# A change to a kernel

A Trainium2 kernel in Tile for eight cores. Each change is traced through the code before it is run; then its result is given, and at the end why.

## The inputs

From the reference program:

~~~python
kernel_name = 'mk_decoder_preln_d1_seqx_r8_41138e'
~~~

The reference program's inputs, by name, type and shape, before any split over the cores:

~~~text
x: bfloat16 [32, 64, 512]
ctx_1024: bfloat16 [32, 64, 128]
mask_SxS2_ff0: bfloat16 [64, 64]
L0_attn_in_proj_w: bfloat16 [18560, 512]
L0_attn_conv_w: bfloat16 [10240, 1, 4]
L0_attn_conv_b: bfloat16 [10240]
L0_attn_dt_bias: bfloat16 [128]
L0_attn_A_log: bfloat16 [128]
L0_attn_D: bfloat16 [128]
L0_attn_norm_w: bfloat16 [8192]
L0_attn_out_w: bfloat16 [512, 8192]
L0_ffn_A: bfloat16 [4, 16, 512]
L0_ffn_B: bfloat16 [4, 512, 16]
L0_ffn_Wr: bfloat16 [4, 512]
~~~

## The kernel

This version passes the check below.

~~~python
import concourse.bass as bass
from concourse import mybir
from concourse.masks import make_identity
AF = mybir.ActivationFunctionType
ALU = mybir.AluOpType
AX = mybir.AxisListType
BF = mybir.dt.bfloat16
F32 = mybir.dt.float32
CORES = ("core_a", "core_b", "hbm")
GROUPS = [list(range(8))]
EPS = 1e-5
def input_shard_spec():
    return {
        "x": (CORES, None, None),
        "ctx_1024": (CORES, None, None),
        "L0_attn_dt_bias": (CORES,),
        "L0_attn_A_log": (CORES,),
        "L0_attn_D": (CORES,),
        "L0_attn_norm_w": (CORES,),
        "L0_attn_out_w": (None, CORES),
    }
def kernel(tc, ins, outs):
    nc = tc.nc
    out = outs[0]
    x_in = ins["x"]
    w_in = ins["L0_attn_in_proj_w"]
    cw_in = ins["L0_attn_conv_w"]
    cb_in = ins["L0_attn_conv_b"]
    V, S, G, T = nc.vector, nc.scalar, nc.gpsimd, nc.tensor
    from contextlib import ExitStack
    with ExitStack() as es:
        cst = es.enter_context(tc.sbuf_pool(name="cst", bufs=1))
        wk = es.enter_context(tc.sbuf_pool(name="wk", bufs=2))
        prt = es.enter_context(tc.sbuf_pool(name="prt", bufs=1))
        raw_es = ExitStack()
        raw = raw_es.enter_context(tc.sbuf_pool(name="raw", bufs=1))
        pp = es.enter_context(tc.psum_pool(name="pp", bufs=2))
        def psA(shape, dt=F32, name="psA"):
            return pp.tile(shape, dt, tag="A", bufs=2, name=name)
        def psS(shape, dt=F32, name="psS"):
            return pp.tile(shape, dt, tag="S", bufs=2, name=name)
        x_raw = cst.tile([128, 2, 512], BF, name="x_raw")
        for q in range(2):
            (nc.sync if q == 0 else nc.scalar).dma_start(out=x_raw[:, q, :], in_=x_in[2 * q:2 * q + 2, :, :].rearrange("s t c -> (s t) c"))
        pid = nc.sync.partition_id()
        w_raw = raw.tile([128, 18, 512], BF, name="w_raw")
        part0 = prt.tile([128, 8, 512], BF, name="part0")
        wdt_raw = part0[0:16, 0, :]
        cw = cst.tile([128, 10, 4], BF, name="cw")
        cbBC = cst.tile([128, 2], BF, name="cbBC")
        ow_raw = w_raw[:, 8:16, :].rearrange("p (k a) h -> p k (a h)", a=2)
        nc.sync.dma_start(out=w_raw[:, 16, :], in_=w_in[bass.ds(pid * 128 + 16384, 128), :])
        nc.sync.dma_start(out=w_raw[:, 17, :], in_=w_in[bass.ds(pid * 128 + 17408, 128), :])
        wx = w_in[bass.ds(pid * 1024 + 8192, 1024), :].rearrange("(c p) h -> p c h", p=128)
        wz = w_in[bass.ds(pid * 1024, 1024), :].rearrange("(c p) h -> p c h", p=128)
        nc.sync.dma_start(out=w_raw[:, 8:12, :], in_=wx[:, 0:4, :])
        nc.sync.dma_start(out=wdt_raw, in_=w_in[bass.ds(pid * 16 + 18432, 16), :])
        nc.sync.dma_start(out=cw[:, 8, :], in_=cw_in[bass.ds(pid * 128 + 8192, 128), :, :].rearrange("p o k -> p (o k)"))
        nc.sync.dma_start(out=cw[:, 9, :], in_=cw_in[bass.ds(pid * 128 + 9216, 128), :, :].rearrange("p o k -> p (o k)"))
        nc.sync.dma_start(out=cbBC[:, 0:1], in_=cb_in[bass.ds(pid * 128 + 8192, 128)].unsqueeze(1))
        nc.sync.dma_start(out=cbBC[:, 1:2], in_=cb_in[bass.ds(pid * 128 + 9216, 128)].unsqueeze(1))
        cbx = cst.tile([128, 8, 64], BF, name="cbx")
        V.memset(cbx[:], 0.0)
        dtb = cst.tile([128, 16], BF, name="dtb")
        alog = cst.tile([128, 16], BF, name="alog")
        dsk = cst.tile([128, 8], BF, name="dsk")
        for t_, nm in ((alog, "L0_attn_A_log"), (dtb, "L0_attn_dt_bias")):
            S.dma_start(out=t_[:], in_=ins[nm][:].unsqueeze(0).broadcast_to([128, 16]))
        for hh in range(2):
            S.dma_start(out=dsk[64 * hh:64 * hh + 64, :], in_=ins["L0_attn_D"][8 * hh:8 * hh + 8].unsqueeze(0).broadcast_to([64, 8]))
        nw = cst.tile([128, 8], BF, name="nw")
        cbT = cst.tile([128, 8], BF, name="cbT")
        ctxr = cst.tile([128, 4, 128], BF, name="ctxr")
        msk = cst.tile([128, 64], BF, name="msk")
        fa = cst.tile([68, 512], BF, name="fa")
        fb = cst.tile([128, 4, 4, 16], BF, name="fb")
        ident = cst.tile([128, 128], BF, name="ident")
        make_identity(nc, ident[:])
        mhalf = cst.tile([128, 1], F32, name="mhalf")
        pmh = cst.tile([128, 2], F32, name="pmh")
        G.memset(pmh[:, 0:1], -0.5)
        G.memset(pmh[:, 1:2], 0.5)
        G.memset(mhalf[:], -0.5)
        trig = cst.tile([128, 128], BF, name="trig")
        G.memset(trig[:], 1.0)
        G.affine_select(out=trig[:], in_=trig[:], pattern=[[-1, 128]], compare_op=ALU.is_gt, fill=0.0, base=0, channel_multiplier=1)
        G.memset(trig[64:128, 0:64], 0.0)
        tri = cst.tile([128, 64], BF, name="tri")
        G.memset(tri[:], 1.0)
        for r in range(2):
            G.affine_select(out=tri[64 * r:64 * r + 64, :], in_=tri[64 * r:64 * r + 64, :], pattern=[[1, 64]],
                            compare_op=ALU.is_ge, fill=0.0, base=0, channel_multiplier=-1)
        onez = cst.tile([128, 64], BF, name="onez")
        G.memset(onez[:], 0.0)
        for r in range(2):
            G.memset(onez[64 * r:64 * r + 1, :], 1.0)
        XP, BP = [], []
        for b in range(2):
            t_ = cst.tile([128, 8, 8, 67], BF, name=f"xp{b}")
            G.memset(t_[:, :, :, 0:3], 0.0)
            XP.append(t_)
            t2 = cst.tile([128, 2, 8, 67], BF, name=f"bp{b}")
            G.memset(t2[:, :, :, 0:3], 0.0)
            BP.append(t2)
        es.enter_context(tc.manual_schedule(engines={mybir.EngineType.PE, mybir.EngineType.Activation, mybir.EngineType.DVE, mybir.EngineType.SP}))
        Aneg = cst.tile([128, 16], F32, name="Aneg")
        dum = cst.tile([128, 1], F32, name="dum")
        def ln_stats(src, n=128, st=None):
            mv = wk.tile([n, 2], F32, tag="ln_mv", name="ln_mv")
            rs = wk.tile([n, 1], F32, tag="ln_rs", name="ln_rs")
            if st is None:
                st = wk.tile([n, 6], F32, tag="ln_st", name="ln_st")
                V.bn_stats(st[:], src)
            V.bn_aggr(mv[:], st[:])
            V.tensor_scalar(rs[:], mv[:, 1:2], EPS, None, op0=ALU.add)
            G.tensor_tensor(rs[:], rs[:], mhalf[0:n, :], op=ALU.pow)
            return mv, rs
        def ln_apply(src, dst, mv, rs):
            V.tensor_scalar(dst, src, mv[:, 0:1], rs[:, 0:1], op0=ALU.subtract, op1=ALU.mult)
        xn = [part0[:, 1, :], w_raw[:, 16, :]]
        snd = [part0[:, 2, :].rearrange("p (a k t) -> p a k t", a=2, t=64), w_raw[:, 17, :].rearrange("p (a k t) -> p a k t", a=2, t=64)]
        xT = [cst.tile([128, 8, 4, 64], BF, name=f"xT{q}") for q in range(4)]
        S.activation(dum[:], mhalf[:], AF.Exp)
        S.activation(Aneg[:], alog[:], AF.Exp)
        S.activation(dum[:], mhalf[:], AF.Softplus)
        WT = cst.tile([128, 4, 18, 128], BF, name="WT")
        WdT = cst.tile([128, 4, 16], BF, name="WdT")
        npr = [0]
        def warm0(n, w, mov):
            wt = psA([64, 512], F32, name="wt")
            for _ in range(n):
                T.matmul(wt[:], w, mov, start=True, stop=True)
        warm0(8, cbx[:, 0, :], cbx[:].rearrange("p c d -> p (c d)"))
        def wprep(c):
            tp = pp.tile([128, 4, 128], BF, tag=("S", "E")[npr[0] // 2 % 2], bufs=2, name="tp")
            for k in range(4):
                T.transpose(tp[:, k, :], w_raw[:, c, 128 * k:128 * k + 128], ident[:])
            if npr[0] % 2:
                S.copy(WT[:, :, c, :], tp[:])
            else:
                V.tensor_copy(WT[:, :, c, :], tp[:])
            npr[0] += 1
        def ln_own(pc):
            ln_apply(x_raw[:, pc, :], xn[pc], *ln_stats(x_raw[:, pc, :]))
        def send_own(pc):
            tp = psA([128, 4, 128], BF, name="tp")
            for k in range(4):
                T.transpose(tp[:, k, :], xn[pc][:, 128 * k:128 * k + 128], ident[:])
            for hf in range(2):
                V.tensor_copy(snd[pc][:, hf], tp[:, :, 64 * hf:64 * hf + 64])
            if pc == 0:
                V.memset(w_raw[0:1, 12:16, 0:1], 0.0)
            with tc.collective(replica_groups=GROUPS, shared_outs=[xT[2 * pc][:], xT[2 * pc + 1][:]], sems=2) as cc:
                inc = [cc.remote_dma_broadcast_einops(
                    xT[2 * pc + hf][:].rearrange("p r k t -> p r (k t)"), snd[pc][:, hf].rearrange("p k t -> p (k t)"),
                    remote_sem=cc.sems[hf], repeat="R p c -> S p R c") for hf in range(2)]
                for hf in range(2):
                    cc.wait_inc(cc.sems[hf], inc[hf], acquire=[xT[2 * pc + hf][:]])
        ln_own(0)
        send_own(0)
        st_own1 = ln_stats(x_raw[:, 1, :])
        nc.sync.dma_start(out=w_raw[:, 12:16, :], in_=wx[:, 4:8, :])
        nc.sync.dma_start(out=cw[:, 0:8, :], in_=cw_in[bass.ds(pid * 1024, 1024), :, :].rearrange("(c p) o k -> p c (o k)", p=128))
        for r in range(2):
            nc.sync.dma_start(out=cbx[64 * r:64 * r + 1, :, :],
                              in_=cb_in[bass.ds(pid * 1024, 1024)].rearrange("(c r d) -> r c d", r=2, d=64)[r:r + 1])
        nc.sync.dma_start(out=cbT[:], in_=cb_in[bass.ds(pid * 1024, 1024)].rearrange("(c p) -> p c", p=128))
        nc.sync.dma_start(out=w_raw[:, 0:8, :], in_=wz)
        nc.sync.dma_start(out=nw[:], in_=ins["L0_attn_norm_w"][:].rearrange("(c p) -> p c", p=128))
        I2 = cst.tile([128, 64], BF, name="I2")
        V.tensor_tensor(I2[:], ident[:, 0:64], ident[:, 64:128], op=ALU.add)
        I4 = cst.tile([128, 32], BF, name="I4")
        V.tensor_tensor(I4[:], I2[:, 0:32], I2[:, 32:64], op=ALU.add)
        V.tensor_scalar(Aneg[:], Aneg[:], -1.0, None, op0=ALU.mult)
        wprep(16)
        wprep(17)
        warm0(4, ident[:, 0:64], w_raw[:, 16, :])
        wprep(8)
        wprep(9)
        wprep(10)
        tp = psA([128, 4, 16], BF, name="tpd")
        for k in range(4):
            T.transpose(tp[:, k, :], part0[0:16, 0, 128 * k:128 * k + 128], ident[0:16, 0:16])
        V.tensor_copy(WdT[:], tp[:])
        dts = [cst.tile([128, 8, 2, 8], F32, name=f"dt2{pc}") for pc in range(2)]
        dAs = [cst.tile([128, 8, 16], BF, name=f"dA{pc}") for pc in range(2)]
        def dtcalc(pc):
            pd = psS([128, 8, 16], F32, name="pd")
            for t in range(8):
                if t == 4:
                    yield
                for k in range(4):
                    for a in range(2):
                        T.matmul(pd[64 * a:64 * a + 64, t, :], xT[2 * pc + t // 4][:, 2 * (t % 4) + a, k, :], WdT[:, k, :],
                                 start=(k == 0), stop=(k == 3), skip_group_check=True)
            v = wk.tile([128, 8, 16], F32, name="dtv", bufs=1)
            V.tensor_tensor(v[:], pd[:], dtb[:].unsqueeze(1).broadcast_to([128, 8, 16]), op=ALU.add)
            dt = wk.tile([128, 8, 16], F32, name="dt", bufs=1)
            S.activation(dt[:], v[:], AF.Softplus)
            if pc == 0:
                S.activation(dum[:], mhalf[:], AF.Exp)
            if pc == 0:
                for r in range(2):
                    V.memset(ctxr[64 * r:64 * r + 1, :, 0:1], 0.0)
            if pc == 1:
                yield
            V.tensor_tensor(dAs[pc][:], dt[:], Aneg[:].unsqueeze(1).broadcast_to([128, 8, 16]), op=ALU.mult)
            for hh, s in ((0, 0), (0, 1), (1, 0), (1, 1)):
                if True:
                    nc.sync.dma_start(out=dts[pc][64 * hh:64 * hh + 64, :, s, :], in_=dt[64 * s:64 * s + 64, :, 8 * hh:8 * hh + 8])
        cwf = cst.tile([128, 2, 4], F32, name="cwf")
        V.tensor_copy(cwf[:], cw[:, 8:10, :])
        cbf = cst.tile([128, 2], F32, name="cbf")
        DI = cst.tile([128, 8, 64], BF, name="DI")
        G.tensor_tensor(DI[:], I2[:].unsqueeze(1).broadcast_to([128, 8, 64]),
                        dsk[:].unsqueeze(2).broadcast_to([128, 8, 64]), op=ALU.mult)
        dgx = cst.tile([128, 4, 8, 64], BF, name="dgx")
        for k in range(4):
            G.tensor_tensor(dgx[:, k], I2[:].unsqueeze(1).broadcast_to([128, 8, 64]),
                            cw[:, 0:8, k].unsqueeze(2).broadcast_to([128, 8, 64]), op=ALU.mult)
        triE = cst.tile([128, 64, 8], BF, name="triE")
        V.tensor_copy(triE[:], tri[:].unsqueeze(2).broadcast_to([128, 64, 8]))
        OWT = cst.tile([128, 8, 4, 128], BF, name="OWT")
        nwf = cst.tile([128, 8], F32, name="nwf")
        cwx = cst.tile([128, 8, 4], F32, name="cwx")
        cbTf = cst.tile([128, 8], F32, name="cbTf")
        NOFF = (2, 4, 3, 3)
        UP = [cst.tile([128, (6, 8)[b], 8, 64], BF, name=f"up{b}") for b in range(2)]
        def owprep():
            for c in range(8):
                tp = psS([128, 4, 128], BF, name="tp")
                for k in range(4):
                    T.transpose(tp[:, k, :], ow_raw[:, k, 128 * c:128 * c + 128], ident[:])
                S.activation(OWT[:, c], tp[:], AF.Copy, scale=nwf[:, c:c + 1])
                yield
        bd = cst.tile([128, 4], BF, name="bd")
        msk4d = cst.tile([128, 64], BF, name="msk4d")
        kT = w_raw[:, 4:6, :].rearrange("p a (b t) -> p (a b) t", t=64)
        Kb = cst.tile([128, 16, 4, 64], BF, name="Kb")
        Vb = cst.tile([128, 32, 2, 17], BF, name="Vb")
        fAT = cst.tile([128, 4, 68], BF, name="fAT")
        fBT = cst.tile([64, 4, 128], BF, name="fBT")
        crep = w_raw[0:64, 0:4, :].rearrange("p a (b c d) -> p (a b) c d", c=4, d=16)
        nident = cst.tile([128, 128], BF, name="nident")
        ones = raw.tile([128, 128], BF, name="ones")
        nsA = cst.tile([128, 68], F32, name="nsA")
        def attn_consts():
            V.tensor_scalar(nident[:], ident[:], -1.0, None, op0=ALU.mult)
            V.memset(ones[:], 1.0)
            for r in range(2):
                G.memset(bd[64 * r:64 * r + 64, :], 1.0)
                G.affine_select(out=bd[64 * r:64 * r + 64, :], in_=bd[64 * r:64 * r + 64, :], pattern=[[-16, 4]], compare_op=ALU.is_ge, fill=0.0, base=0, channel_multiplier=1)
                G.affine_select(out=bd[64 * r:64 * r + 64, :], in_=bd[64 * r:64 * r + 64, :], pattern=[[16, 4]], compare_op=ALU.is_ge, fill=0.0, base=15, channel_multiplier=-1)
            V.memset(Vb[:], 0.0)
            for r in range(2):
                G.tensor_copy(Vb[64 * r:64 * r + 64, :, r, 0:16], ctxr[64 * r:64 * r + 64].rearrange("p s (g d) -> p (s g) d", d=16))
                G.memset(Vb[64 * r:64 * r + 64, :, r, 16:17], 1.0)
            V.tensor_scalar(msk4d[:], msk[:], 4.0, None, op0=ALU.mult)
            yield
            crepf = w_raw[0:64, 0:4, :].rearrange("p a h -> p (a h)")
            for s in range(4):
                tp = psS([128, 4, 64], F32, name="tpk")
                for ct in range(4):
                    o_ = (s * 4 + ct) * 128
                    T.matmul(tp[:, ct, :], crepf[:, o_:o_ + 128], ident[0:64, 0:64], start=True, stop=True)
                V.tensor_copy(kT[:, 4 * s:4 * s + 4, :], tp[:])
                G.tensor_tensor(Kb[:, 4 * s:4 * s + 4], kT[:, 4 * s:4 * s + 4, :].unsqueeze(2).broadcast_to([128, 4, 4, 64]),
                                bd[:].unsqueeze(1).unsqueeze(3).broadcast_to([128, 4, 4, 64]), op=ALU.mult)
                yield
            tp = psS([128, 4, 68], BF, name="tpf")
            for k in range(4):
                T.transpose(tp[:, k, :], fa[:, 128 * k:128 * k + 128], ident[0:68, 0:68])
            V.tensor_copy(fAT[:], tp[:])
            yield
            tp = psS([64, 4, 128], BF, name="tpf2")
            for k in range(4):
                T.transpose(tp[:, k, :], fb[:, k].rearrange("p e r -> p (e r)"), ident[:])
            V.tensor_scalar(fBT[:], tp[:], 2.0, None, op0=ALU.mult)
            tp = psS([128, 68], F32, name="tps")
            for k in range(4):
                T.matmul(tp[:], ones[:], fAT[:, k, :], start=(k == 0), stop=(k == 3))
            V.tensor_scalar(nsA[:], tp[:], -1.0, None, op0=ALU.mult)
            yield
        part = [part0, None]
        ev = [None, None]
        partA, recv = [None], [None]
        class Q:
            pass
        def mkq(qi):
            q = Q()
            q.pc, q.hf = qi // 2, qi % 2
            q.rhs = lambda k: xT[qi][:, :, k, :]
            q.xp, q.bp, q.up = XP[qi % 2], BP[qi % 2], UP[qi % 2]
            q.noff = NOFF[qi]
            q.t0 = (0, 0, 0, 0) if qi else (1, 2)
            q.qi = qi
            q.dt = dts[q.pc][:, 4 * q.hf:4 * q.hf + 4]
            q.dA = dAs[q.pc][:, 4 * q.hf:4 * q.hf + 4]
            q.bc = wk.tile([128, 2, 512], BF, name="bc")
            q.sz = wk.tile([128, 8, 512], BF, name="sz", bufs=1)
            q.xs = wk.tile([128, 4, 1024], BF, name="xs", bufs=1)
            q.L = [None] * 4
            q.cv = [None] * 4
            q.rh = [None] * 4
            q.odd = lambda t: t % 2 == 1
            q.py = [None] * 4
            q.ycv = ((1, 3), (1, 3), (1,), ())[qi]
            q.xac = [None] * 8
            q.g = [None] * 4
            return q
        def inproj(q, c):
            ps = psA([128, 512], F32, name="pin")
            for k in range(4):
                T.matmul(ps[:], WT[:, k, c, :], q.rhs(k), start=(k == 0), stop=(k == 3))
            return ps
        def do_bc(q, b):
            ps = inproj(q, 16 + b)
            S.copy(q.bp[:, b, :, 3:67], ps[:].rearrange("p (s t) -> p s t", t=64))
        def bcconv(q):
            q.ac = [wk.tile([128, 8, 64], F32, name="bcac", bufs=2) for _ in range(2)]
            for b in range(2):
                ac = q.ac[b]
                V.tensor_scalar(ac[:], q.bp[:, b, :, 0:64], cwf[:, b, 0:1], None, op0=ALU.mult)
                yield
                for k in range(1, 4):
                    V.scalar_tensor_tensor(ac[:], q.bp[:, b, :, k:k + 64], cwf[:, b, k:k + 1], ac[:], op0=ALU.mult, op1=ALU.add)
                    yield
        def do_bcsilu(q):
            for b in range(2):
                S.activation(q.bc[:, b, :], q.ac[b][:].rearrange("p s t -> p (s t)"), AF.Silu, bias=cbf[:, b:b + 1])
        def do_x(q, c, v=False, dx=False):
            dx = dx or q.qi == 0
            ps = inproj(q, 8 + c)
            (V.tensor_copy if v else S.copy)(q.xp[:, c, :, 3:67], ps[:].rearrange("p (s t) -> p s t", t=64))
            if c % 4 < q.noff:
                if not dx:
                    ac = q.xac[c] = wk.tile([128, 8, 64], F32, name="xac", bufs=3)
                    S.activation(ac[:], ps[:].rearrange("p (s t) -> p s t", t=64), AF.Identity, bias=cbTf[:, c:c + 1], scale=cwx[:, c, 3:4])
        def xconv(q, c):
            xadd(q, c)
            b = 2 * q.t0[c % 4]
            for k in range(3):
                dst = q.up[:, 2 * (c % 4) + c // 4, b:] if k == 2 else q.xac[c][:, b:]
                V.scalar_tensor_tensor(dst, q.xp[:, c, b:, k:k + 64], cwx[:, c, k:k + 1], q.xac[c][:, b:], op0=ALU.mult, op1=ALU.add)
                yield
        def xadd(q, c):
            if q.xac[c] is None:
                ac = q.xac[c] = wk.tile([128, 8, 64], F32, name="xac", bufs=3)
                V.tensor_scalar(ac[:, 2 * q.t0[c % 4]:], q.xp[:, c, 2 * q.t0[c % 4]:, 3:67], cwx[:, c, 3:4], cbTf[:, c:c + 1], op0=ALU.mult, op1=ALU.add)
        def do_z(q, c):
            ps = inproj(q, c)
            S.activation(q.sz[:, c, :], ps[:], AF.Silu)
        def do_rh(q, t):
            rh = wk.tile([128, 2, 64, 8], BF, name="rh", bufs=4)
            (G if q.qi % 2 else V).tensor_tensor(rh[:], triE[:].unsqueeze(1).broadcast_to([128, 2, 64, 8]), q.dA[:, t].rearrange("p (a h) -> p a h", a=2).unsqueeze(2).broadcast_to([128, 2, 64, 8]), op=ALU.mult)
            q.rh[t] = rh
        def do_e(q, t):
            rh = q.rh[t]
            cv = t == 0 or (q.qi == 0 and t == 3)
            e1 = q.qi == 0 and t == 1
            L = wk.tile([128, 2, 8, 64], BF, name="L", bufs=6)
            pe = [pp.tile([128, 64, 8], F32, tag=(f"cv{s}" if cv else "E" if t == 2 or e1 else "S"), bufs=(1 if cv else 2), name="pe") for s in range(2)]
            for hh in range(2):
                for s in range(2):
                    sl = slice(64 * s, 64 * s + 64)
                    T.matmul(pe[s][64 * hh:64 * hh + 64], trig[sl, sl], rh[sl, hh], start=True, stop=True, skip_group_check=True)
            for s in range(2):
                S.activation(L[:, s], pe[s][:].rearrange("p i h -> p h i"), AF.Exp)
            q.L[t] = L
        def do_ldt(q, t):
            L = q.L[t]
            G.tensor_tensor(L[:], L[:], q.dt[:, t].unsqueeze(3).broadcast_to([128, 2, 8, 64]), op=ALU.mult)
        def do_cb(q, t):
            pcb = psS([128, 2, 64], F32, name="pcb")
            for s in range(2):
                o_ = t * 128 + s * 64
                for hh in range(2):
                    T.matmul(pcb[64 * hh:64 * hh + 64, s, :], q.bc[:, 0, o_:o_ + 64], q.bc[:, 1, o_:o_ + 64], start=True, stop=True, skip_group_check=True)
            cbm = wk.tile([128, 2, 64], BF, name="cbm")
            V.tensor_tensor(cbm[:], pcb[:], tri[:].unsqueeze(1).broadcast_to([128, 2, 64]), op=ALU.mult)
            L = q.L[t]
            V.tensor_tensor(L[:], L[:], cbm[:].unsqueeze(2).broadcast_to([128, 2, 8, 64]), op=ALU.mult)
            (V if q.qi == 3 and t == 3 else G).tensor_tensor(L[:], L[:], DI[:].unsqueeze(1).broadcast_to([128, 2, 8, 64]), op=ALU.add)
        def do_conv(q, t, s):
            noff = sum(t >= v for v in q.t0[:q.noff])
            if s == 0:
                q.cv[t] = [pp.tile([128, 512], F32, tag=(f"cv{r}" if q.odd(t) else "E"), bufs=(1 if q.odd(t) else 2), name=f"cv{r}") for r in range(2)]
                for c, s_ in [(c, s_) for s_ in range(2) for c in range(noff)]:
                    for r in range(2):
                        for hh in range(2):
                            o_ = 256 * s_ + 64 * c
                            T.matmul(q.cv[t][r][64 * hh:64 * hh + 64, o_:o_ + 64], q.up[64 * r:64 * r + 64, 2 * c + hh, 2 * t + s_, :],
                                     I2[64 * r:64 * r + 64, :], start=True, stop=True, skip_group_check=True)
                for hh in range(2 if noff < 4 else 0):
                    for r in range(2):
                        T.matmul(q.cv[t][r][64 * hh:64 * hh + 64, :].rearrange("p (s c d) -> p s c d", s=2, d=64)[:, :, noff:], onez[64 * r:64 * r + 64, :],
                                 cbx[64 * r:64 * r + 64, 4 * hh + noff:4 * hh + 4, :].unsqueeze(1).broadcast_to([64, 2, 4 - noff, 64]),
                                 start=True, stop=False, skip_group_check=True)
            pc_ = q.cv[t]
            for c in range(noff, 4):
                for k in range(4):
                    for r in range(2):
                        for hh in range(2):
                            o_ = 256 * s + 64 * c
                            T.matmul(pc_[r][64 * hh:64 * hh + 64, o_:o_ + 64],
                                     q.xp[64 * r:64 * r + 64, 4 * hh + c, 2 * t + s, k:k + 64],
                                     dgx[64 * r:64 * r + 64, k, 4 * hh + c, :], start=False, stop=(k == 3), skip_group_check=True)
            if s == 1:
                for r in range(2):
                    S.activation(q.xs[:, t].rearrange("p (c r d) -> p r c d", r=2, d=64)[:, r],
                                 pc_[r][:].rearrange("p (c d) -> p c d", d=64), AF.Silu)
        def do_y(q, t, gate=True):
            cvt = t in q.ycv
            py = q.py[t] = [pp.tile([128, 4, 128], F32, tag=(f"cv{hh}" if cvt else "S" if q.qi == 3 and t == 1 else "E"), bufs=(1 if cvt else 2), name="py") for hh in range(2)]
            L = q.L[t]
            for s in range(2):
                for c in range(4):
                    for hh in range(2):
                        for r in range(2):
                            sl = slice(64 * hh, 64 * hh + 64)
                            o_ = ((s * 4 + c) * 2 + r) * 64
                            T.matmul(py[hh][64 * r:64 * r + 64, c, 64 * s:64 * s + 64], q.xs[sl, t, o_:o_ + 64], L[sl, s, 2 * c + r, :],
                                     start=True, stop=True, skip_group_check=True)
            if gate:
                do_g(q, t)
        def do_g(q, t):
            py = q.py[t]
            g = wk.tile([128, 8, 128], BF, name="g")
            o_ = t * 128
            for hh in range(2):
                V.tensor_tensor(g[:, 4 * hh:4 * hh + 4, :], py[hh][:], q.sz[:, 4 * hh:4 * hh + 4, o_:o_ + 128], op=ALU.mult)
            q.g[t] = g
        def out_gen(q, t, pgt="S"):
            g = q.g[t]
            pg = pp.tile([128, 32], F32, tag=pgt, bufs=(1 if pgt == "cv0" else 2), name="pg")
            for c in range(8):
                for j in range(4):
                    T.matmul(pg[32 * j:32 * j + 32, :], g[:, c, 32 * j:32 * j + 32], g[:, c, 32 * j:32 * j + 32],
                             start=(c == 0), stop=(c == 7), tile_position=(0, 32 * j), skip_group_check=True)
            dsc = wk.tile([128, 32], BF, name="dsc")
            ss = wk.tile([128, 1], F32, name="ss")
            V.scalar_tensor_tensor(dsc[:], pg[:], 1.0, I4[:], op0=ALU.mult, op1=ALU.mult, accum_out=ss[:])
            V.tensor_scalar(ss[:], ss[:], 1.0 / 1024, EPS, op0=ALU.mult, op1=ALU.add)
            G.tensor_tensor(ss[:], ss[:], mhalf[:], op=ALU.pow)
            yield
            sp = q.pc == 1 and q.hf == 1 and t == 3
            po = [psA([128, 512], F32, name="po")]
            if sp:
                po.append(psS([128, 256], F32, name="po"))
            for h in range(len(po)):
                for c in range(8):
                    if sp:
                        T.matmul(po[h][:, 0:256], g[:, c, :], OWT[:, c].rearrange("p k m -> p (k m)")[:, 256 * h:256 * h + 256], start=(c == 0), stop=(c == 7))
                    else:
                        T.matmul(po[h][:], g[:, c, :], OWT[:, c].rearrange("p k m -> p (k m)"), start=(c == 0), stop=(c == 7))
                    if c == 3 and h == 0:
                        yield
            yield
            if q.pc == 0 or q.hf == 0:
                for a in range(2):
                    S.activation(part[q.pc][64 * q.hf:64 * q.hf + 64, 2 * t + a, :], po[0][64 * a:64 * a + 64, :], AF.Copy, scale=ss[64 * a:64 * a + 64, 0:1])
            else:
                for h in range(2):
                    for a in range(2):
                        src = po[h][64 * a:64 * a + 64, 0:256] if sp else po[0][64 * a:64 * a + 64, 256 * h:256 * h + 256]
                        dst = partA[0][64 * h:64 * h + 64, 2 * t + a, :]
                        if t == 2:
                            V.tensor_scalar(dst, src, ss[64 * a:64 * a + 64, 0:1], None, op0=ALU.mult)
                        else:
                            S.activation(dst, src, AF.Copy, scale=ss[64 * a:64 * a + 64, 0:1])
            yield
        def do_out(q, t):
            for _ in out_gen(q, t, "S" if t else "cv0" if q.ycv else "E"):
                pass
        reds = [None, None]
        def rscat(pc, sl=slice(0, 128)):
            if reds[pc] is None:
                reds[pc] = wk.tile([128, 512], BF, name="red", bufs=2)
            red = reds[pc][sl]
            src = part[pc][sl]
            with tc.collective(replica_groups=GROUPS, shared_outs=[red], shared_ins=[src], sems=1) as cc:
                inc = cc.remote_dma_broadcast_einops(red, src, remote_sem=cc.sems[0],
                                                     reduce="R p S c -> S p c", op=ALU.add)
                cc.wait_inc(cc.sems[0], inc, acquire=[red], acquire_for_writing=[src])
        WARM = [3, 5, 2]
        def warm(n):
            if n:
                wt = psS([128, 512], F32, name="wt")
            for _ in range(n):
                T.matmul(wt[:], ident[:], OWT[:, 0].rearrange("p k m -> p (k m)"), start=True, stop=True)
        def tail(pc, last):
            red = reds[pc]
            x1 = wk.tile([128, 512], F32, name="x1", bufs=1)
            if not last:
                V.tensor_tensor(x1[:], red[:], x_raw[:, pc, :], op=ALU.add)
            else:
                px = [pp.tile([128, 256], F32, tag="E", bufs=2, name="px") for _ in range(2)]
                for h in range(2):
                    cs = slice(256 * h, 256 * h + 256)
                    T.matmul(px[h][:], ident[:], x_raw[:, 1, cs], start=True, stop=False, skip_group_check=True)
                    T.matmul(px[h][0:64], ident[0:64, 0:64], red[0:64, cs], start=False, stop=True, skip_group_check=True)
                warm(WARM[0])
                for h in range(2):
                    for R in range(8):
                        hl = slice(64 * h, 64 * h + 64)
                        T.matmul(px[h][64:128], ident[hl, hl], recv[0][hl, R, :], start=False, stop=(R == 7), skip_group_check=True)
                warm(WARM[1])
            qn = wk.tile([128, 512], BF, name="qn", bufs=1)
            scl = wk.tile([128, 2], F32, name="scl", bufs=1)
            if not last:
                st = ln_stats(x1[:])
                ln_apply(x1[:], qn[:], *st)
            else:
                st = wk.tile([128, 2, 6], F32, name="st1", bufs=1)
                mv = wk.tile([128, 2], F32, tag="ln_mv", name="ln_mv")
                for h in range(2):
                    V.bn_stats(st[:, h, :], px[h][:])
                V.bn_aggr(mv[:], st[:])
                for h in range(2):
                    V.tensor_scalar(qn[:, 256 * h:256 * h + 256], px[h][:], mv[:, 0:1], None, op0=ALU.subtract)
                V.tensor_scalar(scl[:], mv[:, 1:2].broadcast_to([128, 2]), EPS, None, op0=ALU.add)
                for h in range(2):
                    S.copy(x1[:, 256 * h:256 * h + 256], px[h][:])
                G.tensor_tensor(scl[:], scl[:], pmh[:], op=ALU.pow)
                istd = wk.tile([128, 128], BF, name="istd", bufs=1)
            x2 = wk.tile([128, 512], F32, name="x2", bufs=1)
            x2b = wk.tile([128, 512], BF, name="x2b", bufs=1)
            st2 = wk.tile([128, 2, 6], F32, name="st2", bufs=1)
            t72 = wk.tile([128, 72], F32, name="t72", bufs=1)
            V.memset(t72[:, 68:72], -1e30)
            yield
            tq = psS([128, 4, 128], BF, name="tq")
            for k in range(4):
                T.transpose(tq[:, k, :], qn[:, 128 * k:128 * k + 128], ident[:])
            qT = wk.tile([128, 4, 128], BF, name="qT", bufs=1)
            (V.tensor_copy if last else S.copy)(qT[:], tq[:])
            if last:
                warm(WARM[2])
                V.tensor_scalar(istd[:], ident[:], scl[:, 1:2], None, op0=ALU.mult)
                V.tensor_scalar(scl[:, 0:1], scl[:, 0:1], 0.25, None, op0=ALU.mult)
            yield
            scp, prs, pTs, pv = [None] * 4, [None] * 4, [None] * 4, [None] * 2
            def sc_one(ct):
                ps = [psS([128, 4, 64], name=f"sc{r}") for r in range(2)]
                for r in range(2):
                    T.matmul(ps[r][:], ident[:], msk4d[:].unsqueeze(1).broadcast_to([128, 4, 64]), start=True, stop=False, skip_group_check=True)
                for s in range(2):
                    for r in range(2):
                        sl = slice(64 * s, 64 * s + 64)
                        T.matmul(ps[r][sl], qT[64 * r:64 * r + 64, ct, sl], Kb[64 * r:64 * r + 64, (2 * pc + s) * 4 + ct], start=False, stop=False, skip_group_check=True)
                mx = wk.tile([128, 8], BF, name="mx")
                for r in range(2):
                    V.tensor_reduce(mx[:, 4 * r:4 * r + 4], ps[r][:], axis=AX.X, op=ALU.max)
                scp[ct] = (ps, mx)
            def sub_one(ct):
                ps, mx = scp[ct]
                pr = wk.tile([128, 512], BF, name="pr")
                for r in range(2):
                    T.matmul(ps[r][:], nident[:], mx[:, 4 * r:4 * r + 4].unsqueeze(2).broadcast_to([128, 4, 64]), start=False, stop=True, skip_group_check=True)
                for r in range(2):
                    S.activation(pr[:, 256 * r:256 * r + 256], ps[r][:].rearrange("p h t -> p (h t)"), AF.Exp, scale=0.25)
                prs[ct] = pr
            def sc(ct):
                if not last:
                    return sc_one(ct)
                tags, nb = (("S", "S"), 2) if not last or ct == 2 else (("E", "E"), 2) if ct == 1 else (("cv0", "cv1"), 1)
                ps = [pp.tile([128, 4, 64], F32, tag=tags[r], bufs=nb, name=f"sc{r}") for r in range(2)]
                def msk_mm(start, stop):
                    for r in range(2):
                        T.matmul(ps[r][:], istd[:], msk4d[:].unsqueeze(1).broadcast_to([128, 4, 64]), start=start, stop=stop, skip_group_check=True)
                for s in range(2):
                    for r in range(2):
                        sl = slice(64 * s, 64 * s + 64)
                        T.matmul(ps[r][sl], qT[64 * r:64 * r + 64, ct, sl], Kb[64 * r:64 * r + 64, (2 * pc + s) * 4 + ct], start=True, stop=False, skip_group_check=True)
                msk_mm(False, False)
                mx = wk.tile([128, 8], BF, name="mx")
                for r in range(2):
                    V.tensor_reduce(mx[:, 4 * r:4 * r + 4], ps[r][:], axis=AX.X, op=ALU.max)
                scp[ct] = (ps, mx)
            def sub(ct):
                if not last:
                    return sub_one(ct)
                ps, mx = scp[ct]
                pr = wk.tile([128, 512], BF, name="pr")
                for r in range(2):
                    T.matmul(ps[r][:], nident[:], mx[:, 4 * r:4 * r + 4].unsqueeze(2).broadcast_to([128, 4, 64]), start=False, stop=True, skip_group_check=True)
                for r in range(2):
                    S.activation(pr[:, 256 * r:256 * r + 256], ps[r][:].rearrange("p h t -> p (h t)"), AF.Exp, scale=scl[:, 0:1])
                prs[ct] = pr
            def tr(ct):
                tpp = psA([128, 4, 128], BF, name="tpp")
                for j in range(4):
                    T.transpose(tpp[:, j, :], prs[ct][:, 128 * j:128 * j + 128], ident[:])
                pT = wk.tile([128, 4, 128], BF, name="pT")
                (S.copy if not last or ct >= 2 else V.tensor_copy)(pT[:], tpp[:])
                pTs[ct] = pT
            def av(ct):
                if ct % 2 == 0:
                    pv[ct // 2] = pp.tile([128, 16, 17], F32, tag="E", bufs=2, name="pv") if last else pp.tile([128, 16, 17], F32, tag="cv1", bufs=1, name="pv")
                for j in range(4):
                    hp = (ct % 2) * 4 + j
                    gidx = 2 * ct + j // 2
                    for s in range(2):
                        T.matmul(pv[ct // 2][64 * s:64 * s + 64, 2 * hp:2 * hp + 2, :], pTs[ct][:, j, 64 * s:64 * s + 64],
                                 Vb[:, (2 * pc + s) * 8 + gidx], start=True, stop=True, skip_group_check=True)
            rcs, obs = [None] * 2, [None] * 2
            def n1(b):
                rc = wk.tile([128, 16], F32, name="rc")
                V.reciprocal(rc[:], pv[b][:, :, 16])
                ob = wk.tile([128, 16, 16], F32, name="ob", bufs=2)
                V.tensor_tensor(ob[:], pv[b][:, :, 0:16], rc[:].unsqueeze(2).broadcast_to([128, 16, 16]), op=ALU.mult)
                obs[b] = ob
            def n2(b):
                hs_ = slice(256 * b, 256 * b + 256)
                V.tensor_tensor(x2b[:, hs_], obs[b][:].rearrange("p h d -> p (h d)"), x1[:, hs_], op=ALU.add)
                V.bn_stats(st2[:, b, :], x2b[:, hs_])
            def n4(b):
                hs_ = slice(256 * b, 256 * b + 256)
                (V if last else G).tensor_tensor(x2[:, hs_], obs[b][:].rearrange("p h d -> p (h d)"), x1[:, hs_], op=ALU.add)
            fT = wk.tile([128, 4, 128], BF, name="fT", bufs=1)
            def n3(b):
                tq = (psA if last else psS)([128, 2, 128], BF, name="tqf")
                for k in range(2):
                    o_ = 128 * (2 * b + k)
                    T.transpose(tq[:, k, :], x2b[:, o_:o_ + 128], ident[:])
                (S.copy if last else V.tensor_copy)(fT[:, 2 * b:2 * b + 2, :], tq[:])
            seq = ([[(sc, 0)], [(sc, 1)], [(sub, 0)], [(sc, 2)], [(sub, 1)], [(tr, 0)], [(sub, 2)], [(sc, 3)], [(tr, 1)], [(av, 0)],
                    [(sub, 3)], [(tr, 2)], [(av, 1)], [(tr, 3), (n1, 0)], [(n2, 0), (av, 2)], [(n3, 0), (av, 3)], [(n1, 1), (n2, 1)]] if last else
                   [[(sc, 0)], [(sub, 0)], [(sc, 1), (tr, 0)], [(sub, 1), (av, 0)], [(sc, 2), (tr, 1)], [(sub, 2), (av, 1), (n1, 0)],
                    [(sc, 3), (tr, 2), (n2, 0)], [(sub, 3), (av, 2), (n4, 0)], [(tr, 3), (n3, 0)], [(av, 3), (n1, 1), (n2, 1)]])
            for i, st_ in enumerate(seq):
                if i:
                    yield
                for f_, ct in st_:
                    f_(ct)
            mv = wk.tile([128, 2], F32, tag="ln_mv", name="mv2")
            V.bn_aggr(mv[:], st2[:])
            rs = wk.tile([128, 1], F32, tag="ln_rs", name="rs2")
            V.tensor_scalar(rs[:], mv[:, 1:2], EPS, None, op0=ALU.add)
            G.tensor_tensor(rs[:], rs[:], mhalf[:], op=ALU.pow)
            yield
            n3(1)
            yield
            pm = psS([128, 68], F32, name="pm")
            for k in range(4):
                T.matmul(pm[:], fT[:, k, :], fAT[:, k, :], start=(k == 0), stop=(k == 3))
            V.scalar_tensor_tensor(t72[:, 0:68], nsA[:], mv[:, 0:1], pm[:], op0=ALU.mult, op1=ALU.add)
            lg = t72[:, 64:68]
            m8 = wk.tile([128, 8], F32, name="m8")
            V.max(m8[:], t72[:, 64:72])
            hr = wk.tile([128, 1], F32, name="hr")
            V.tensor_scalar(hr[:], rs[:], -0.5, None, op0=ALU.mult)
            hs = wk.tile([128, 1], F32, name="hs")
            V.tensor_scalar(hs[:], m8[:, 0:1], m8[:, 1:2], hr[:, 0:1], op0=ALU.add, op1=ALU.mult)
            th = wk.tile([128, 4], F32, name="th")
            S.activation(th[:], lg, AF.Tanh, bias=hs[:, 0:1], scale=rs[:, 0:1])
            sel = wk.tile([128, 4], F32, name="sel")
            V.tensor_scalar(sel[:], lg, m8[:, 1:2], rs[:, 0:1], op0=ALU.is_ge, op1=ALU.mult)
            if last:
                n4(0)
            V.scalar_tensor_tensor(th[:], th[:], 1.0, sel[:], op0=ALU.add, op1=ALU.mult)
            mg = wk.tile([128, 4, 16], BF, name="mg")
            V.tensor_tensor(mg[:], t72[:, 0:64].rearrange("p (e r) -> p e r", r=16), th[:].unsqueeze(2).broadcast_to([128, 4, 16]), op=ALU.mult)
            n4(1)
            yield
            tm = psS([64, 128], BF, name="tm")
            T.transpose(tm[:], mg[:].rearrange("p e r -> p (e r)"), ident[:])
            mT = wk.tile([64, 128], BF, name="mT")
            V.tensor_copy(mT[:], tm[:])
            yield
            o4 = out[:, :, :].rearrange("(r q s) t c -> q (s t) r c", q=2, s=2)
            nh = 2 if last else 1
            sl = [slice(512 // nh * h, 512 // nh * (h + 1)) for h in range(nh)]
            x3 = [wk.tile([128, 512 // nh], BF, name=f"x3{pc}{h}", bufs=1) for h in range(nh)]
            for h in range(nh):
                pdl = (psA if h else psS)([128, 512 // nh], F32, name="pdl")
                T.matmul(pdl[:], mT[:], fBT[:].rearrange("p k m -> p (k m)")[:, sl[h]], start=True, stop=True)
                V.tensor_tensor(x3[h][:], pdl[:], x2[:, sl[h]], op=ALU.add)
            with tc.collective(replica_groups=GROUPS, shared_outs=[ev[pc][:, :, sl[h]] for h in range(nh)], sems=nh) as cc:
                inc = [cc.remote_dma_broadcast_einops(ev[pc][:, :, sl[h]], x3[h][:], remote_sem=cc.sems[h], repeat="R p c -> S p R c") for h in range(nh)]
                for h in range(nh):
                    cc.wait_inc(cc.sems[h], inc[h], acquire=[ev[pc][:, :, sl[h]]])
            for h in range(nh):
                (nc.sync if h == 0 else nc.scalar).dma_start(out=o4[pc][:, :, sl[h]], in_=ev[pc][:, :, sl[h]])
        def step_all(gen):
            for _ in gen:
                pass
        def step(gen, n=1):
            for _ in range(n):
                if gen is not None:
                    next(gen, None)
        XSL = (0, 1, 3, 4, 5)
        def phase_b(q, qn, side=None, tl=None):
            bg = qn.bg = bcconv(qn)
            xo = [0, 4, 1, 5, 2, 6, 3, 7]
            def dv():
                for c in xo[0:2 * qn.noff]:
                    yield from xconv(qn, c)
            qn.dv = dv()
            for h in range(8):
                t, s = h // 2, h % 2
                do_conv(q, t, s)
                do_z(q, h)
                if h == 0:
                    do_bcsilu(q)
                step(side)
                step(bg, (0, 0, 0, 1, 1, 1, 2, 1)[h])
                if 1 <= h <= 4:
                    do_cb(q, h - 1)
                if h in (2, 4):
                    do_bc(qn, h // 2 - 1)
                if h in XSL:
                    do_x(qn, xo[XSL.index(h)], dx=(h == 0))
                    if h == 0:
                        xadd(qn, xo[0])
                if (h <= 3 if qn.qi % 2 else 3 <= h <= 6):
                    do_rh(qn, h if qn.qi % 2 else h - 3)
                step(qn.dv, (0, 2, 3, 3, 3, 2, 2, 0)[h] if qn.noff == 4 else (0, 2, 2, 2, 2, 2, 1, 0)[h])
                step(tl)
            S.activation(dum[:], mhalf[:], AF.Exp)
            do_x(qn, xo[5], dx=(qn.qi != 2))
            do_e(qn, 0)
            do_ldt(qn, 0)
            step(side)
            do_y(q, 0)
            do_x(qn, xo[6], v=(qn.qi != 3), dx=True)
            do_e(qn, 1)
            do_ldt(qn, 1)
            step(side)
            do_x(qn, xo[7], dx=True)
            do_y(q, 1)
            step(qn.dv, 2)
            do_e(qn, 2)
            step(side)
            step(qn.dv)
            do_e(qn, 3)
            step(tl)
        def phase_a(q, qn, mid=None):
            do_out(q, 0)
            do_ldt(qn, 2)
            if qn.noff == 4:
                step(qn.dv, 2)
            step(mid)
            do_y(q, 2)
            do_out(q, 1)
            do_ldt(qn, 3)
            step(qn.dv, 2)
            if qn.noff < 4:
                step(qn.bg, 1)
            step(mid)
            do_y(q, 3)
            S.activation(dum[:], mhalf[:], AF.Silu)
            do_out(q, 2)
            step(qn.dv, 9)
            if qn.noff < 4:
                step(qn.bg, 1)
            do_out(q, 3)
            step(qn.bg, 9)
            step(mid)
        q0 = mkq(0)
        do_bc(q0, 0)
        do_bc(q0, 1)
        wprep(11)
        step_all(dtcalc(0))
        ln_apply(x_raw[:, 1, :], xn[1], *st_own1)
        for r in range(2):
            nc.sync.dma_start(out=ctxr[64 * r:64 * r + 64], in_=ins["ctx_1024"][:, :, :].rearrange("s t c -> t s c"))
        for r in range(2):
            nc.sync.dma_start(out=msk[64 * r:64 * r + 64], in_=ins["mask_SxS2_ff0"][:, :])
        nc.sync.dma_start(out=fa[0:64, :], in_=ins["L0_ffn_A"][:, :, :].rearrange("e r f -> (e r) f"))
        nc.sync.dma_start(out=fa[64:68, :], in_=ins["L0_ffn_Wr"][:, :])
        for e in range(4):
            nc.sync.dma_start(out=fb[:, :, e, :], in_=ins["L0_ffn_B"][e].rearrange("(c p) r -> p c r", p=128))
        V.tensor_copy(cbf[:], cbBC[:])
        bg = bcconv(q0)
        def dv0_():
            for c in (0, 4, 1, 5, 2, 6)[0:2 * q0.noff]:
                yield from xconv(q0, c)
        dv0 = dv0_()
        for c in range(8):
            if c == 2:
                V.tensor_copy(cwx[:], cw[:, 0:8, :])
                V.tensor_copy(cbTf[:], cbT[:])
            if c == 0:
                do_rh(q0, 0)
            do_x(q0, c, v=(c == 0))
            step(bg)
            if c % 2 == 0 and c > 0:
                do_rh(q0, c // 2)
            step(dv0, (0, 0, 0, 0, 1, 1, 1, 0)[c])
            if c < 4:
                wprep(12 + c)
            else:
                wprep(2 * c - 8)
                wprep(2 * c - 7)
            if c % 2 == 1:
                do_e(q0, c // 2)
                do_ldt(q0, c // 2)
            if c == 4:
                nc.sync.dma_start(out=ow_raw, in_=ins["L0_attn_out_w"][:, :].rearrange("(c p) k -> p c k", p=128))
            if c == 5:
                send_own(1)
        step(bg, 9)
        V.tensor_copy(nwf[:], nw[:])
        step(dv0, 24)
        G.tensor_copy(crep, ctxr[0:64].rearrange("p s (g d) -> p (s g) d", d=16).unsqueeze(2).broadcast_to([64, 32, 4, 16]))
        pman = tc.manual_schedule(engines={mybir.EngineType.Pool})
        pman.__enter__()
        q1 = mkq(1)
        ow = owprep()
        phase_b(q0, q1, side=ow)
        step(ow, 9)
        phase_a(q0, q1, mid=dtcalc(1))
        rscat(0, slice(0, 64))
        q2 = mkq(2)
        ac = attn_consts()
        phase_b(q1, q2, side=ac)
        step(ac, 9)
        raw_es.close()
        late = es.enter_context(tc.sbuf_pool(name="late", bufs=1, reuse_waits="tile"))
        part[1] = late.tile([128, 8, 512], BF, name="part1")
        partA[0] = late.tile([128, 8, 256], BF, name="partA")
        recv[0] = late.tile([128, 8, 256], BF, name="recv")
        for i in range(2):
            ev[i] = part[i]
        phase_a(q1, q2)
        rscat(0, slice(64, 128))
        q3 = mkq(3)
        tg = tail(0, False)
        def tg_pre():
            for _ in range(2):
                yield
            next(tg)
            for _ in range(4):
                yield
            next(tg)
            yield
        phase_b(q2, q3, tl=tg_pre())
        og = [out_gen(q2, t, "cv0") for t in range(4)]
        sched = [0, 0, 0, "t", "Y2", 1, "t", 0, "d", 1, "t", "d", "d", 1, "t", 1, "Y3", 2, "t", "d", 2, "t", "d", 2, "t", "d", 3, "t", 2, "d", 3, "t", 3, "t", 3]
        for it in sched:
            if it == "t":
                step(tg)
            elif it in ("Y2", "Y3"):
                do_ldt(q3, int(it[1]))
                do_y(q2, int(it[1]))
            elif it == "d":
                if next(q3.dv, True):
                    step(q3.bg)
            else:
                step(og[it])
        S.activation(dum[:], mhalf[:], AF.Silu)
        step(q3.dv, 9)
        step(q3.bg, 9)
        pman.__exit__(None, None, None)
        rscat(1, slice(0, 64))
        do_conv(q3, 0, 0)
        do_z(q3, 0)
        do_conv(q3, 0, 1)
        do_z(q3, 1)
        do_bcsilu(q3)
        step(tg)
        do_conv(q3, 1, 0)
        do_z(q3, 2)
        step(tg)
        do_conv(q3, 1, 1)
        do_z(q3, 3)
        do_cb(q3, 0)
        do_conv(q3, 2, 0)
        step(tg)
        do_cb(q3, 1)
        do_z(q3, 4)
        step(tg)
        do_conv(q3, 2, 1)
        do_z(q3, 5)
        step(tg)
        do_cb(q3, 2)
        do_z(q3, 6)
        step(tg)
        do_y(q3, 0, gate=False)
        do_z(q3, 7)
        do_g(q3, 0)
        do_conv(q3, 3, 0)
        do_conv(q3, 3, 1)
        do_y(q3, 1)
        do_out(q3, 0)
        do_cb(q3, 3)
        do_y(q3, 2)
        do_out(q3, 1)
        do_y(q3, 3)
        og = [out_gen(q3, 2), out_gen(q3, 3)]
        step(og[0], 2)
        step(og[1])
        step(og[0], 2)
        step(og[1], 3)
        with tc.collective(replica_groups=GROUPS, shared_outs=[recv[0][64 * h:64 * h + 64] for h in range(2)], sems=2) as cc:
            inc = [cc.remote_dma_broadcast_einops(recv[0][64 * h:64 * h + 64], partA[0][64 * h:64 * h + 64], remote_sem=cc.sems[h],
                                                  rearrange="R p S c -> S p R c") for h in range(2)]
            for h in range(2):
                cc.wait_inc(cc.sems[h], inc[h], acquire=[recv[0][64 * h:64 * h + 64]])
        step(tg, 30)
        for _ in tail(1, True):
            pass
~~~

## The check

Each version is built for the chip and then run in the instruction-level simulator with its race detector on. The run must end, and the outputs must be finite and agree with the reference within bounds. A version can fail by a data race, a semaphore race, a deadlock, NaN or inf, wrong values, a read of memory that it has not written, or a refusal by the build. The simulator fills memory that was never written with NaN and refuses most reads of bytes that still belong to an earlier tile. Tile gives a tile its slot at its first write; tiles of one tag take their slots in the order in which the code first writes them, while other ready work may be reordered; a deadlock over slots is found when the kernel is built.

## Change 1, to the kernel above

~~~diff
--- before.py
+++ after.py
@@ -294,6 +294,7 @@
             q.noff = NOFF[qi]
             q.t0 = (0, 0, 0, 0) if qi else (1, 2)
             q.qi = qi
+            q.pcs = ((), (2,), (), ())[qi]
             q.dt = dts[q.pc][:, 4 * q.hf:4 * q.hf + 4]
             q.dA = dAs[q.pc][:, 4 * q.hf:4 * q.hf + 4]
             q.bc = wk.tile([128, 2, 512], BF, name="bc")
@@ -336,6 +337,12 @@
                 if not dx:
                     ac = q.xac[c] = wk.tile([128, 8, 64], F32, name="xac", bufs=3)
                     S.activation(ac[:], ps[:].rearrange("p (s t) -> p s t", t=64), AF.Identity, bias=cbTf[:, c:c + 1], scale=cwx[:, c, 3:4])
+        def xconvp(q, c):
+            ac = q.xac[c]
+            for k in range(3):
+                tm_ = wk.tile([128, 8, 64], BF, name="xtm", bufs=1)
+                G.tensor_tensor(tm_[:], q.xp[:, c, :, k:k + 64], cw[:, c, k:k + 1].unsqueeze(1).broadcast_to([128, 8, 64]), op=ALU.mult)
+                G.tensor_tensor(q.up[:, 2 * (c % 4) + c // 4] if k == 2 else ac[:], tm_[:], ac[:], op=ALU.add)
         def xconv(q, c):
             xadd(q, c)
             b = 2 * q.t0[c % 4]
@@ -695,6 +702,8 @@
             xo = [0, 4, 1, 5, 2, 6, 3, 7]
             def dv():
                 for c in xo[0:2 * qn.noff]:
+                    if c in qn.pcs:
+                        continue
                     yield from xconv(qn, c)
             qn.dv = dv()
             for h in range(8):
@@ -717,6 +726,8 @@
                     do_rh(qn, h if qn.qi % 2 else h - 3)
                 step(qn.dv, (0, 2, 3, 3, 3, 2, 2, 0)[h] if qn.noff == 4 else (0, 2, 2, 2, 2, 2, 1, 0)[h])
                 step(tl)
+            for c in qn.pcs:
+                xconvp(qn, c)
             S.activation(dum[:], mhalf[:], AF.Exp)
             do_x(qn, xo[5], dx=(qn.qi != 2))
             do_e(qn, 0)
@@ -734,6 +745,9 @@
             step(side)
             step(qn.dv)
             do_e(qn, 3)
+            for c in xo[6:2 * qn.noff]:
+                ac = qn.xac[c] = wk.tile([128, 8, 64], F32, name="xac", bufs=3)
+                S.activation(ac[:], qn.xp[:, c, :, 3:67], AF.Identity, bias=cbTf[:, c:c + 1], scale=cwx[:, c, 3:4])
             step(tl)
         def phase_a(q, qn, mid=None):
             do_out(q, 0)
~~~

### Trace

1. The diff, hunk by hunk.
 - `mkq`: adds `q.pcs`, which is `(2,)` for qi 1 and empty otherwise.
 - `xconvp`: new Pool code. It adds tag `xtm` (`[128,8,64]` BF, bufs=1, 1 KiB per partition), reads `q.xp`, `cw` and `q.xac[c]`, and writes `q.up` block 2*(c%4)+c//4.
 - `dv()` in `phase_b`: skips any c in `qn.pcs`.
 - After the h loop: `xconvp(qn, c)` for each c in `qn.pcs`.
 - End of `phase_b`: new `xac` tiles, written by ScalarE for c in `xo[6:2 * qn.noff]`.

2. Who is affected? `phase_b` runs with qn = q1, q2, q3. NOFF is (2, 4, 3, 3). For q2 and q3, `xo[6:6]` is empty and `pcs` is empty, so nothing changes. Only q1 (noff 4) changes: `xo[6:8]` = 3, 7, and c = 2 moves to Pool.

3. Operands of `xconvp`. All are SBUF: `tm_`, `q.xp`, `cw`, `ac` and `q.up`. GpSimd may use them because none is in PSUM. For c=2 the target is up block 2*2+0 = 4, which lies within the 8 blocks of UP[1]. The shapes are [128,8,64] throughout, and `cw[:, 2, k:k+1]` is [128,1], unsqueezed to [128,1,1] and broadcast. `cw[:, 0:8, :]` is loaded by the sync DMA before `wprep(16)`, so it is written. These operands close.

4. Is `xac[2]` written before `xconvp` reads it? XSL is (0, 1, 3, 4, 5), so at h=5 `do_x(qn, xo[4])` runs with c=2 and dx=False. Its `S.activation(ac[:], ...)` makes the tile, and `S.copy` or the V form fills `q.xp[:, 2]`. `xconvp` comes after the loop, so its reads follow those writes.

5. What does the skip do to the counts in the unchanged step line? `step(qn.dv, (0, 2, 3, 3, 3, 2, 2, 0)[h] if qn.noff == 4 ...)` was not altered. Each `next` of `dv` runs one `scalar_tensor_tensor`, the first of a channel also running `xadd`, so each channel takes three steps. The cumulative counts after h=0..7 are 0, 2, 5, 8, 11, 13, 15, 15.
 - Before the change, the order 0, 4, 1, 5, 2 gives 5*3 = 15 steps, so the loop ended exactly with c=2.
 - After it, the order is 0, 4, 1, 5, 6, 3, 7. Steps 1-3 are c=0, 4-6 c=4, 7-9 c=1, 10-12 c=5, and 13-15 c=6.

6. The channels against their producers.
 - c=0: `do_x` at h=0, first step at h=1.
 - c=4: `do_x` at h=1, steps 4-5 at h=2.
 - c=1: `do_x` at h=3, steps 7-8 at h=3, after it in code.
 - c=5: `do_x` at h=4, steps 10-11 at h=4, after it.
 - c=6: step 13 falls at h=5, the second of two steps there (12 and 13). Steps 14 and 15 fall at h=6. Its producer is `do_x(qn, xo[5], dx=(qn.qi != 2))`, which stands after the h loop.
 So `xconv(q1, 6)` is issued in full before its input is produced.

7. What does step 13 read? `xconv` calls `xadd`. `q.xac[6]` is None, so it runs `V.tensor_scalar(ac[:, 0:], q.xp[:, 6, 0:, 3:67], cwx[:, 6, 3:4], cbTf[:, 6:7], ...)`. Here q1.xp is XP[1].

8. Could earlier code have filled XP[1][:, 6, :, 3:67]? XP[1] is a `cst` tile with its own name, and its only earlier write is `G.memset(t_[:, :, :, 0:3], 0.0)`, which covers columns 0-2. The q0 prologue writes XP[0], since `mkq` picks `XP[qi % 2]`. q1 is the first user of XP[1]. Columns 3:67 of channel 6 are therefore unwritten at step 13.

9. Could the scheduler move the read later? Vector and Activation are both under `manual_schedule`, and dependencies follow traced order. The later `do_x` write becomes a write after that read, so the dependence runs the wrong way. The read meets never-written bytes, which the simulator holds as NaN. Step 15 writes `q.up[:, 5, ...]` from that `ac`, and `do_conv(q1, ...)` multiplies it by I2. The damage would reach the outputs.

10. Slots of tag `xac` (bufs=3): is there a cycle met earlier, at build? The order of first writes is 0, 4, 1, 5, 2, 6, then c=3 by V. Steps 16-18 after the loop run `xconv(3)` while `xac[3]` is None. The new ScalarE tile for c=3 follows, then the one for c=7.
 - c=5 reuses c=0's slot, released at step 3.
 - c=2 reuses c=4's slot, released at step 6.
 - c=6 reuses c=1's slot, released at step 9.
 - c=3 (V) takes c=5's slot, done at step 12.
 - The second c=3 tile can take c=6's slot, done at step 15, or that of c=2, freed by `xconvp` on Pool, which is issued earlier.
 - c=7 can take the other of these two, or that of the first c=3 tile, done at step 18.
 No slot waits on a later instruction. The second c=3 tile is written and never read, which is waste only.

11. `xtm` with bufs=1: three successive tiles on one engine, each read by the add after its multiply. Tile orders their reuse. Space grows by 1 KiB.

12. Weighing. The read of XP[1] channel 6 at h=5 of the first `phase_b` is certain on every schedule, because dependencies follow traced order. The slot and operand checks show nothing that would stop the build first. The forecast is a failure by a read of memory never written, brought on by the unchanged step counts running one channel ahead.

Verdict before the run: it reads memory that it has not written, or goes out of bounds (chance of passing: 3 in 100).

### Result

The version read memory that it had not written, or went out of bounds.

~~~text
concourse.bass_interp.WorkerFailure: Worker process crashed during simulation: 7 (exit code 1), 8 (exit code 1)
Worker 7 raised RuntimeError: Attempt to read data for sbuf tensor xp1_167 (id: 29) accessed memory that's uninitialized
(The other workers' errors are in this exception's `raised`, and on stderr.)
~~~

## Trying a fix

Step 6 found this fault: `xp1_167` is `XP[1]`, whose channel 6 `xadd` reads at h=5. The change's `continue` set it off. The repair must supply a loop total of 12 steps instead of 15; the count tuple does that and keeps the skip.

~~~diff
--- before.py
+++ after.py
@@ -725,5 +725,5 @@
                 if (h <= 3 if qn.qi % 2 else 3 <= h <= 6):
                     do_rh(qn, h if qn.qi % 2 else h - 3)
-                step(qn.dv, (0, 2, 3, 3, 3, 2, 2, 0)[h] if qn.noff == 4 else (0, 2, 2, 2, 2, 2, 1, 0)[h])
+                step(qn.dv, (0, 2, 3, 3, 3, 1, 0, 0)[h] if qn.noff == 4 else (0, 2, 2, 2, 2, 2, 1, 0)[h])
                 step(tl)
             for c in qn.pcs:
~~~

Twelve steps end with channel 5. The three steps after the loop run channel 6 behind its `do_x`, and `phase_a` runs channels 3 and 7 from the ScalarE tiles. In tag `xac` channel 3 takes channel 5's slot and channel 7 takes channel 2's, freed by the earlier `xconvp`, so no cycle arises. The space is unchanged from a version that built. The remaining risk is the BF rounding of the products in `xtm`, which affects one channel block and looks small. Chance of passing: 91 in 100.

The patched version passed the check.

The patched version passed, so with 12 steps in the loop channel 6 is read only after its `do_x`, and the `xtm` rounding stayed within the bounds; it was not run on a chip. The patch cures the fault and gives up no part of the change. "must supply a loop total of 12 steps" is too strict: a smaller total would also keep channel 6 out of the loop.

## Why change 1 failed

The rule, from the check's text, is that a version can fail by a read of memory that it has not written. Before the change, the same 15 steps covered channels 0, 4, 1, 5 and 2, and `do_x` for c=2 is issued at h=5, ahead of step 13. That order protected these lines.

A chip would be harmed (not run): stale SBUF bytes would go into `q.up` block 5, which `do_conv(q1, ...)` multiplies by `I2`.

The trace in hindsight. The forecast was right. Steps 5 and 6 decided it, and steps 7 and 8 found the unwritten columns.

One clause of step 8 is too wide: by step 13 the `do_x` calls of q1 had also written columns 3:67 of XP[1] for channels 0, 4, 1, 5 and 2, so `G.memset` was the only earlier write for channel 6, not for the whole tile. Its conclusion about channel 6 stands.

The run stopped inside simulation, so the build had gone through; a deadlock over slots would have been found there, which agrees with step 10. The wasted second c=3 tile of step 10 is absent from the patched version: its steps 13 to 15 run c=6, and c=3 then uses the ScalarE tile.

To carry over. When a change drops an item from a generator that is advanced by hand-written step counts, recount which item each step now serves, and check that its producer is issued before that step.
